# A change to a kernel

A Trainium2 kernel in raw Bass for eight cores. Each change is traced through the code before it is run; then its result is given, and at the end why.

## The inputs

From the reference program:

~~~python
kernel_name = 'mk_recurrent_d1_jaxref_2048_4adb8e'
def setup_inputs(seed: int = 0):
    np.random.seed(seed)
    _w = jnp.asarray
    def _L0_attn_setup():
        import jax, jax.numpy as jnp
        import numpy as np
        HIDDEN = 2048
        NUM_HEADS = 16
        HEAD_DIM = 128
        BLOCK_SIZE = 64
        NUM_ACTIVE_BLOCKS = 4
        NEG_INF = -1e+30
        def _block_diagonal_additive_mask(seq_len: int) -> jnp.ndarray:
            bandwidth = NUM_ACTIVE_BLOCKS // 2
            bid = jnp.arange(seq_len) // BLOCK_SIZE
            active = jnp.abs(bid[:, None] - bid[None, :]) <= bandwidth
            return jnp.where(active, 0.0, NEG_INF).astype(jnp.float32)
        key = jax.random.key(seed)
        k0, k1, k2, k3, k4 = jax.random.split(key, 5)
        B, S = (2, 2048)
        scale = 1.0 / np.sqrt(HIDDEN)
        return {'hidden_states': jax.random.normal(k0, (B, S, HIDDEN), dtype=jnp.float32), 'Wq': jax.random.normal(k1, (HIDDEN, NUM_HEADS * HEAD_DIM), dtype=jnp.float32) * scale, 'Wk': jax.random.normal(k2, (HIDDEN, NUM_HEADS * HEAD_DIM), dtype=jnp.float32) * scale, 'Wv': jax.random.normal(k3, (HIDDEN, NUM_HEADS * HEAD_DIM), dtype=jnp.float32) * scale, 'Wo': jax.random.normal(k4, (NUM_HEADS * HEAD_DIM, HIDDEN), dtype=jnp.float32) * scale}
    _L0_attn_in = _L0_attn_setup()
    def _L0_ffn_setup():
        import jax, jax.numpy as jnp
        import numpy as np
        HIDDEN = 2048
        INTER = 5632
        B, S = (2, 2048)
        def _ternary(key, shape):
            return jax.random.randint(key, shape, -1, 2).astype(jnp.float32)
        key = jax.random.key(seed)
        ks = jax.random.split(key, 7)
        x = jax.random.normal(ks[0], (B, S, HIDDEN), dtype=jnp.float32)
        gate_w = _ternary(ks[1], (INTER, HIDDEN))
        up_w = _ternary(ks[2], (INTER, HIDDEN))
        down_w = _ternary(ks[3], (HIDDEN, INTER))
        gate_s = jax.random.uniform(ks[4], (INTER,), minval=0.01, maxval=0.1, dtype=jnp.float32)
        up_s = jax.random.uniform(ks[5], (INTER,), minval=0.01, maxval=0.1, dtype=jnp.float32)
        down_s = jax.random.uniform(ks[6], (HIDDEN,), minval=0.01, maxval=0.1, dtype=jnp.float32)
        return {'x': x, 'gate_w': gate_w, 'up_w': up_w, 'down_w': down_w, 'gate_s': gate_s, 'up_s': up_s, 'down_s': down_s}
    _L0_ffn_in = _L0_ffn_setup()
    _d = {
        "L0_attn_hidden_states": _L0_attn_in["hidden_states"],
        "L0_attn_Wq": _L0_attn_in["Wq"],
        "L0_attn_Wk": _L0_attn_in["Wk"],
        "L0_attn_Wv": _L0_attn_in["Wv"],
        "L0_attn_Wo": _L0_attn_in["Wo"],
        "L0_ffn_gate_w": _L0_ffn_in["gate_w"],
        "L0_ffn_up_w": _L0_ffn_in["up_w"],
        "L0_ffn_down_w": _L0_ffn_in["down_w"],
        "L0_ffn_gate_s": _L0_ffn_in["gate_s"],
        "L0_ffn_up_s": _L0_ffn_in["up_s"],
        "L0_ffn_down_s": _L0_ffn_in["down_s"],
    }
    _x0 = _d["L0_attn_hidden_states"]
    _d["L0_attn_hidden_states"] = jax.random.normal(jax.random.fold_in(jax.random.key(seed), 1), (16, 2048, 2048), dtype=_x0.dtype)
    del _x0
    return _d
~~~

## The kernel

This version passes the check below.

~~~python
import numpy as np
import ml_dtypes
import concourse.bass as bass
import concourse.mybir as mybir
from concourse.bass_utils import run_bass_kernel_spmd
from contextlib import ExitStack
BFNP = ml_dtypes.bfloat16
F32 = mybir.dt.float32
BF16 = mybir.dt.bfloat16
AF = mybir.ActivationFunctionType
ALU = mybir.AluOpType
AX = mybir.AxisListType
S_LEN = 2048
DM = 2048
NH = 16
HD = 128
INTER = 5632
NIC = INTER // 128
BPC = 2
TOK = BPC * S_LEN
NW = 4
SCALE = float(HD) ** -0.5
NEG = -1e30
N_QKV = 256
U_WIN = 120
N_ATT = 256
R = 5
NST = 3
QT = tuple(2048 * h for h in range(4))
KT = tuple(8192 + 2048 * h for h in range(4))
VSB = (16384, 20480)
VW = (24576, 28672)
ATT = (32768, 33536)
OST = (34304, 34816)
ATTT = (35328, 36096)
LNX = (37120, 39168)
XN = tuple(41216 + 8192 * c for c in range(5))
X0 = (4096, 12288, 20480, 28672, 73984, 78080)
AOW = (0, 8192)
SIL = (36864, 37888)
XTR = (38912, 39936, 82176)
XNW = (65792, 73984)
ARENA = 83200
def hdn(ic):
    return 41216 + 1024 * ic if ic < 24 else 16384 + 1024 * (ic - 24)
def band(qb):
    t0 = max(0, 128 * qb - 128)
    t1 = min(S_LEN, 128 * qb + 256)
    w = t1 - t0
    corners = []
    if qb >= 1:
        corners.append((64, 128, 0, 64))
    if qb <= 14:
        corners.append((0, 64, w - 64, w))
    return t0, w, corners
def by_chunk(q):
    return q % 8 == 0 or q % 8 == 7
def r_qk(q, i):
    return 4 * q + i
def r_gu(w, ic, which):
    return 64 + 152 * w + 2 * ic + which
def r_dn(w, hb, k):
    return 64 + 152 * w + 88 + 4 * hb + k
def u_gu(w, ic, tc):
    return N_QKV + U_WIN * w + 2 * ic + tc
def u_dn(w, hb, tc):
    return N_QKV + U_WIN * w + 88 + 2 * hb + tc
def load_order():
    o = [("r", r_qk(0, 0)), ("v", 0, 0), ("v", 0, 1), ("r", r_qk(0, 1)), ("r", r_qk(0, 2)), ("r", r_qk(0, 3))]
    o += [("x", t) for t in range(6, 16)]
    for q in range(1, 16):
        tiles = [("x", t) for t in range(16 + 4 * (q - 3), 20 + 4 * (q - 3))] if 3 <= q <= 6 else []
        o += tiles[:1] + [("v", q, 0), ("v", q, 1)]
        for i in range(4):
            o += [("r", r_qk(q, i))] + tiles[i + 1:i + 2]
    o += [("r", r) for r in range(64, 64 + 152 * NW)]
    return o
LOADS = load_order()
POS = {item: n for n, item in enumerate(LOADS)}
CAST_NO = {item: n for n, item in enumerate(i for i in LOADS if i[0] != "x")}
def build():
    nc = bass.Bass("TRN2", target_bir_lowering=False)
    def dram(name, shape, dt, kind):
        return nc.dram_tensor(name, shape, dt, kind=kind).ap()
    x = dram("x", [TOK, DM], F32, "ExternalInput")
    xtr = dram("xtr", [16, 8, 128, 512], F32, "ExternalInput")
    wqk = dram("wqk", [16, 2, 128, 2048], F32, "ExternalInput")
    wv = dram("wv", [8, 2, 128, 2048], F32, "ExternalInput")
    gu = dram("gu", [NIC, 2, 128, 2048], F32, "ExternalInput")
    dw = dram("dw", [16, 128, INTER], F32, "ExternalInput")
    wo = dram("wo", [16, 128, 2048], F32, "ExternalInput")
    gs = dram("gs", [128, NIC], F32, "ExternalInput")
    us = dram("us", [128, NIC], F32, "ExternalInput")
    ds = dram("ds", [128, 16], F32, "ExternalInput")
    ident = dram("ident", [128, 128], BF16, "ExternalInput")
    out = dram("out", [16, 8, 128, 512], F32, "ExternalOutput")
    xn_h = dram("xn_h", [4, 512, DM], BF16, "Internal")
    xt_h = dram("xt_h", [4, 128, 8192], BF16, "Internal")
    ao_h = dram("ao_h", [8, 128, NH, 512], BF16, "Internal")
    with ExitStack() as es:
        ec = es.enter_context
        arena = ec(nc.sbuf_tensor("arena", [128, ARENA], BF16))
        ring = ec(nc.sbuf_tensor("ring", [128, R, 2048], BF16))
        stage = ec(nc.sbuf_tensor("stage", [128, NST, 2048], F32))
        ident_sb = ec(nc.sbuf_tensor("ident_sb", [128, 128], BF16))
        bn6 = [ec(nc.sbuf_tensor(f"bn6_{i}", [128, 24], F32)) for i in range(2)]
        mv = [ec(nc.sbuf_tensor(f"mv{i}", [128, 2], F32)) for i in range(2)]
        eps_t = ec(nc.sbuf_tensor("eps_t", [128, 1], F32))
        lnv = [ec(nc.sbuf_tensor(f"lnv{i}", [128, 1], F32)) for i in range(2)]
        ngm = [ec(nc.sbuf_tensor(f"ngm{i}", [128, 1], F32)) for i in range(2)]
        nmr = [ec(nc.sbuf_tensor(f"nmr{i}", [128, 1], F32)) for i in range(2)]
        rstd = [ec(nc.sbuf_tensor(f"rstd{i}", [128, 1], F32)) for i in range(2)]
        mx = ec(nc.sbuf_tensor("mx", [128, 2], F32))
        nms = ec(nc.sbuf_tensor("nms", [128, 2], F32))
        sums = ec(nc.sbuf_tensor("sums", [128, 2], F32))
        inv = ec(nc.sbuf_tensor("inv", [128, 2], F32))
        gs_sb = ec(nc.sbuf_tensor("gs_sb", [128, NIC], F32))
        us_sb = ec(nc.sbuf_tensor("us_sb", [128, NIC], F32))
        ds_sb = ec(nc.sbuf_tensor("ds_sb", [128, 16], F32))
        pu = [ec(nc.psum_tensor(f"pu{i}", [128, 512], F32)) for i in range(4)]
        ps = ec(nc.psum_tensor("ps", [128, 2, 512], F32))
        pav = ec(nc.psum_tensor("pav", [128, 512], F32))
        def semaphore(name):
            return ec(nc.semaphore(name))
        id_in = semaphore("id_in")
        c_in = semaphore("c_in")
        c_set = semaphore("c_set")
        x0_in = [semaphore(f"x0_in{i}") for i in range(6)]
        st_in = [semaphore(f"st_in{i}") for i in range(NST)]
        wcast = semaphore("wcast")
        bn_done = semaphore("bn_done")
        mv_done = semaphore("mv_done")
        ngm_done = semaphore("ngm_done")
        ln_done = semaphore("ln_done")
        rs_done = semaphore("rs_done")
        nmr_done = semaphore("nmr_done")
        xn_done = semaphore("xn_done")
        xn2_done = semaphore("xn2_done")
        x_mm = semaphore("x_mm")
        x_ev = semaphore("x_ev")
        xt_st = [semaphore(f"xt_st{i}") for i in range(4)]
        xn_st = [semaphore(f"xn_st{i}") for i in range(4)]
        xn_in = [semaphore(f"xn_in{i}") for i in range(5)]
        u_a = semaphore("u_a")
        u_b = semaphore("u_b")
        dw_rel = semaphore("dw_rel")
        ev_a = semaphore("ev_a")
        ev_v = semaphore("ev_v")
        ev_u = semaphore("ev_u")
        s_mm = semaphore("s_mm")
        s_msk = semaphore("s_msk")
        s_max = semaphore("s_max")
        s_nms = semaphore("s_nms")
        s_exp = semaphore("s_exp")
        s_inv = semaphore("s_inv")
        s_nrm = semaphore("s_nrm")
        t_in = [semaphore(f"t_in{i}") for i in range(2)]
        av_mm = semaphore("av_mm")
        av_ev = semaphore("av_ev")
        ao_st = [semaphore(f"ao_st{i}") for i in range(2)]
        xnw_in = [semaphore(f"xnw_in{i}") for i in range(2)]
        aow_in = [semaphore(f"aow_in{i}") for i in range(2)]
        xt_in = [semaphore(f"xt_in{i}") for i in range(3)]
        o_add = semaphore("o_add")
        o_st = [semaphore(f"o_st{i}") for i in range(3)]
        blk = ec(nc.Block())
        def bf(lo, n):
            return arena[:, lo:lo + n]
        def f32(lo, n):
            return arena[:, lo:lo + 2 * n].bitcast(F32)
        def wait_cast(e, item):
            e.wait_ge(wcast, CAST_NO[item] + 1)
        def wait_piece_used(e, r):
            if r < 64:
                q, i = r // 4, r % 4
                e.wait_ge(u_a, 16 * q + (12 + i if by_chunk(q) else 4 * i + 3) + 1)
                return
            w, k = (r - 64) // 152, (r - 64) % 152
            if k < 88:
                e.wait_ge((u_a, u_b)[k % 2], u_gu(w, k // 2, 1) + 1)
                return
            hb, k = (k - 88) // 4, (k - 88) % 4
            if k < 2:
                e.wait_ge(dw_rel, 2 * (16 * w + hb) + k + 1)
            else:
                e.wait_ge((u_a, u_b)[k - 2], u_dn(w, hb, 1) + 1)
        def sync_program(sp):
            def load_piece(n, item):
                slot = n % NST
                if n >= NST:
                    prev = LOADS[n - NST]
                    if prev[0] == "x" and prev[1] < 16:
                        sp.wait_ge(xn_done, prev[1] + 1)
                    elif prev[0] == "x":
                        sp.wait_ge(xn2_done, prev[1] - 15)
                    else:
                        sp.wait_ge(wcast, CAST_NO[prev] + 1)
                cols = 2048
                if item[0] == "x":
                    src = x[128 * item[1]:128 * (item[1] + 1), :]
                elif item[0] == "v":
                    src = wv[item[1] % 8, item[2]]
                elif item[1] < 64:
                    q, i = item[1] // 4, item[1] % 4
                    src = wqk[2 * (q % 8) + i // 2, i % 2]
                else:
                    k = (item[1] - 64) % 152
                    if k < 88:
                        src = gu[k // 2, k % 2]
                    elif (k - 88) % 4 == 3:
                        src = wo[(k - 88) // 4]
                    else:
                        c0 = 2048 * ((k - 88) % 4)
                        cols = min(2048, INTER - c0)
                        src = dw[(k - 88) // 4][:, c0:c0 + cols]
                sp.dma_start(out=stage[:, slot, 0:cols], in_=src).then_inc(st_in[slot], 16)
            def load_x0(t):
                sp.dma_start(out=f32(X0[t], 2048), in_=x[128 * t:128 * (t + 1), :]).then_inc(x0_in[t], 16)
            def load_xnw(w):
                for tc in range(2):
                    if w:
                        sp.wait_ge(u_b, u_dn(w - 1, 0, 0))
                    else:
                        sp.wait_ge(u_b, (128, 244)[tc])
                    if w < 2:
                        for c in range(4):
                            sp.wait_ge(xt_st[c], 128)
                        sp.dma_start(out=bf(XNW[tc], 8192), in_=xt_h[2 * w + tc]).then_inc(xnw_in[tc], 16)
                    else:
                        sp.dma_start(out=bf(XNW[tc], 8192).rearrange("p (c t) -> p c t", t=512),
                                     in_=xn_h[2 * w + tc - 4], transpose=True).then_inc(xnw_in[tc], 16)
            def load_aow(w):
                if w:
                    sp.wait_ge(u_b, u_dn(w - 1, 15, 1) + 1)
                else:
                    sp.wait_ge(s_mm, N_ATT)
                    for i in range(2):
                        sp.wait_ge(ao_st[i], 16 * 64)
                for tc in range(2):
                    sp.dma_start(out=bf(AOW[tc], 8192).rearrange("p (c t) -> p c t", t=512),
                                 in_=ao_h[2 * w + tc]).then_inc(aow_in[tc], 16)
            def load_xtr(w, hb, tc):
                n = 32 * w + 2 * hb + tc
                if n >= 3:
                    sp.wait_ge(o_st[n % 3], 16 * (n // 3))
                else:
                    sp.wait_ge(av_mm, N_ATT)
                sp.dma_start(out=f32(XTR[n % 3], 512), in_=xtr[hb, 2 * w + tc]).then_inc(xt_in[n % 3], 16)
            for t in range(4):
                load_x0(t)
                if t == 0:
                    sp.dma_start(out=ident_sb[:], in_=ident).then_inc(id_in, 16)
            for n, item in enumerate(LOADS):
                load_piece(n, item)
                if item == ("r", r_qk(0, 1)):
                    load_x0(4)
                if item == ("r", r_qk(0, 2)):
                    load_x0(5)
                if item == ("x", 15):
                    sp.dma_start(out=gs_sb[:], in_=gs).then_inc(c_in, 16)
                    sp.dma_start(out=us_sb[:], in_=us).then_inc(c_in, 16)
                    sp.dma_start(out=ds_sb[:], in_=ds).then_inc(c_in, 16)
                for w in range(NW):
                    if item == ("r", r_gu(w, 1, 1)) and w == 0:
                        load_xnw(0)
                    if item == ("r", r_gu(w, 12, 0)):
                        load_aow(w)
                    if item == ("r", r_dn(w, 3, 3)) and w < NW - 1:
                        load_xnw(w + 1)
                    for hb in range(16):
                        after = ("r", r_dn(w, hb + 1, 3)) if hb < 15 else \
                            ("r", r_gu(w + 1, 1, 1)) if w < NW - 1 else ("r", r_dn(w, 15, 3))
                        if item == after:
                            load_xtr(w, hb, 0)
                            load_xtr(w, hb, 1)
            for k in range(3):
                sp.wait_ge(o_st[k], 16 * len(range(k, 128, 3)))
        def pool_program(gp):
            for n, item in enumerate(LOADS):
                if item[0] == "x":
                    continue
                slot = n % NST
                gp.wait_ge(st_in[slot], 16 * (n // NST + 1))
                if item[0] == "v":
                    q, half = item[1], item[2]
                    if q == 1:
                        gp.wait_ge(xn_done, 4)
                    if q >= 2:
                        gp.wait_ge(u_b, 16 * (q - 1))
                    gp.tensor_copy(bf(VW[q % 2] + 2048 * half, 2048), stage[:, slot, :]).then_inc(wcast, 1)
                else:
                    r = item[1]
                    if r >= R:
                        wait_piece_used(gp, r - R)
                    k = (r - 64) % 152 - 88 if r >= 64 else -1
                    cols = 1536 if k >= 0 and k % 4 == 2 else 2048
                    gp.tensor_copy(ring[:, r % R, 0:cols], stage[:, slot, 0:cols]).then_inc(wcast, 1)
        def tensor_program(te):
            def qk_group(u):
                q, j = u // 16, u % 16
                seq = q // 8
                i, tc = (j % 4, j // 4) if by_chunk(q) else (j // 4, j % 4)
                cg = 4 * seq + tc
                if tc == 0:
                    wait_cast(te, ("r", r_qk(q, i)))
                if q % 8 == 0 and i == 0:
                    if seq == 0:
                        te.wait_ge(x_ev, 8 * (tc + 1))
                    else:
                        te.wait_ge(xn_in[cg % 5], 128)
                if u >= 2:
                    te.wait_ge(ev_a, u - 1)
                wsl = ring[:, r_qk(q, i) % R, :]
                for hc in range(16):
                    mm = te.matmul(pu[2 * (u % 2)][:], wsl[:, 128 * hc:128 * (hc + 1)],
                                   bf(XN[cg % 5] + 512 * hc, 512), start=(hc == 0), stop=(hc == 15))
                mm.then_inc(u_a, 1)
            def v_group(u):
                q, j = u // 16, u % 16
                cg = 4 * (q // 8) + j // 4
                if j == 0:
                    wait_cast(te, ("v", q, 1))
                if u >= 2:
                    te.wait_ge(ev_v, u - 1)
                for hc in range(16):
                    mm = te.matmul(pu[2 * (u % 2) + 1][:, 0:256],
                                   bf(XN[cg % 5] + 512 * hc + 128 * (j % 4), 128),
                                   bf(VW[q % 2] + 256 * hc, 256), start=(hc == 0), stop=(hc == 15))
                mm.then_inc(u_b, 1)
            def scores(a):
                q, qb = a // 16, a % 16
                t0, wd, _ = band(qb)
                if qb == 0:
                    te.wait_ge(ev_a, 16 * (q + 1))
                if a:
                    te.wait_ge(s_exp, a)
                for sl in range(2):
                    h = (2 * q + sl) % 4
                    mm = te.matmul(ps[:, sl, 0:wd], bf(QT[h] + 128 * qb, 128), bf(KT[h] + t0, wd),
                                   start=True, stop=True)
                mm.then_inc(s_mm, 1)
            def values(a):
                q, qb = a // 16, a % 16
                t0, wd, _ = band(qb)
                n = wd // 128
                if qb == 0:
                    te.wait_ge(ev_v, 16 * (q + 1))
                te.wait_ge(t_in[a % 2], 16 * (a // 2 + 1))
                if a:
                    te.wait_ge(av_ev, a)
                for sl in range(2):
                    for c in range(n):
                        mm = te.matmul(pav[:, 128 * sl:128 * (sl + 1)],
                                       bf(VSB[q % 2] + 256 * (t0 // 128 + c) + 128 * sl, 128),
                                       bf(ATTT[a % 2] + wd * sl + 128 * c, 128), start=(c == 0), stop=(c == n - 1))
                mm.then_inc(av_mm, 1)
            def gate_up(w, ic, tc, which):
                u = u_gu(w, ic, tc)
                f = u - N_QKV
                if tc == 0:
                    wait_cast(te, ("r", r_gu(w, ic, which)))
                if which == 0:
                    if ic == 0:
                        te.wait_ge(xnw_in[tc], 16 * (w + 1))
                    te.wait_ge(ev_a, u - 1)
                elif f >= 2:
                    te.wait_ge(ev_u, f - 1)
                else:
                    te.wait_ge(ev_v, N_QKV + f - 1)
                wsl = ring[:, r_gu(w, ic, which) % R, :]
                for hc in range(16):
                    mm = te.matmul(pu[2 * (u % 2) + which][:], wsl[:, 128 * hc:128 * (hc + 1)],
                                   bf(XNW[tc] + 512 * hc, 512), start=(hc == 0), stop=(hc == 15))
                mm.then_inc((u_a, u_b)[which], 1)
            def down(w, hb, tc):
                u = u_dn(w, hb, tc)
                f = u - N_QKV
                te.wait_ge(ev_a, u - 1)
                if hb == 0 and tc == 0:
                    te.wait_ge(ev_u, f - 2)
                for ic in range(NIC):
                    if tc == 0 and ic % 16 == 0:
                        wait_cast(te, ("r", r_dn(w, hb, ic // 16)))
                    if hb == 0 and tc == 0 and ic == NIC - 1:
                        te.wait_ge(ev_u, f)
                    mm = te.matmul(pu[2 * (u % 2)][:],
                                   ring[:, r_dn(w, hb, ic // 16) % R, 128 * (ic % 16):128 * (ic % 16 + 1)],
                                   bf(hdn(ic) + 512 * tc, 512), start=(ic == 0), stop=(ic == NIC - 1))
                    if tc == 1 and ic in (15, 31):
                        mm.then_inc(dw_rel, 1)
                mm.then_inc(u_a, 1)
                if tc == 0:
                    wait_cast(te, ("r", r_dn(w, hb, 3)))
                if hb == 0:
                    te.wait_ge(aow_in[tc], 16 * (w + 1))
                te.wait_ge(ev_u, f - 1)
                wsl = ring[:, r_dn(w, hb, 3) % R, :]
                for dc in range(16):
                    mm = te.matmul(pu[2 * (u % 2) + 1][:], wsl[:, 128 * dc:128 * (dc + 1)],
                                   bf(AOW[tc] + 512 * dc, 512), start=(dc == 0), stop=(dc == 15))
                mm.then_inc(u_b, 1)
            def transpose_x(t):
                te.wait_ge(xn_done, t + 1)
                for half in range(2):
                    if t:
                        te.wait_ge(x_ev, 2 * t - 1 + half)
                    for k in range(8):
                        mm = te.transpose(ps[:, half, :].bitcast(BF16)[:, 128 * k:128 * (k + 1)],
                                          bf(LNX[t % 2] + 1024 * half + 128 * k, 128), ident_sb[:])
                    mm.then_inc(x_mm, 1)
            te.wait_ge(id_in, 16)
            for t in range(4):
                transpose_x(t)
            for u in range(16):
                qk_group(u)
                v_group(u)
                for t in ((4,), (5,), (6, 7))[u] if u < 3 else (u + 5,) if u < 11 else ():
                    transpose_x(t)
            for a in range(N_ATT):
                scores(a)
                f = a - (N_ATT - 16)
                if f < 0:
                    qk_group(a + 16)
                else:
                    gate_up(0, f // 2, f % 2, 0)
                if a >= 2:
                    values(a - 2)
                if f < 0:
                    v_group(a + 16)
                else:
                    gate_up(0, f // 2, f % 2, 1)
            for w in range(NW):
                for ic in range(0 if w else 8, NIC):
                    for tc in range(2):
                        gate_up(w, ic, tc, 0)
                        if w == 0 and ic == 8:
                            values(N_ATT - 2 + tc)
                        gate_up(w, ic, tc, 1)
                for hb in range(16):
                    for tc in range(2):
                        down(w, hb, tc)
        def vector_program(ve):
            ve.memset(eps_t[:], 1e-5).then_inc(c_set, 1)
            def ln_stats(t, quarters):
                if t < 6:
                    ve.wait_ge(x0_in[t], 16)
                    tile = f32(X0[t], 2048)
                else:
                    n = POS[("x", t)]
                    ve.wait_ge(st_in[n % NST], 16 * (n // NST + 1))
                    tile = stage[:, n % NST, :]
                if t >= 2 and 0 in quarters:
                    ve.wait_ge(mv_done, t - 1)
                for c in quarters:
                    i = ve.bn_stats(bn6[t % 2][:, 6 * c:6 * (c + 1)], tile[:, 512 * c:512 * (c + 1)])
                    if c == 3:
                        i.then_inc(bn_done, 1)
                        ve.wait_ge(bn_done, t + 1)
                        if 2 <= t < 18:
                            ve.wait_ge(xn_done, t - 1)
                        elif t >= 18:
                            ve.wait_ge(xn2_done, t - 17)
                        ve.bn_aggr(mv[t % 2][:], bn6[t % 2][:]).then_inc(mv_done, 1)
                        if t < 16:
                            ve.wait_ge(mv_done, t + 1)
                            ve.tensor_scalar(ngm[t % 2][:], mv[t % 2][:, 0:1], -1.0, None,
                                             op0=ALU.mult).then_inc(ngm_done, 1)
            def ln_apply(t):
                slot = POS[("x", t)] % NST
                ve.wait_ge(rs_done, t + 1)
                if t < 18:
                    ve.wait_ge(x_mm, 32)
                else:
                    ve.wait_ge(xn_st[(t - 2) % 4], 16 * ((t - 18) // 4 + 1))
                ve.tensor_scalar(bf(LNX[t % 2], 2048), stage[:, slot, :], mv[t % 2][:, 0:1], rstd[t % 2][:, 0:1],
                                 op0=ALU.subtract, op1=ALU.mult).then_inc(xn2_done, 1)
            def move_x(t):
                for half in range(2):
                    ve.wait_ge(x_mm, 2 * t + half + 1)
                    ve.tensor_copy(
                        bf(XN[t // 4], 8192).rearrange("p (c t) -> p c t", t=512)[:, 8 * half:8 * half + 8, 128 * (t % 4):128 * (t % 4 + 1)],
                        ps[:, half, :].bitcast(BF16).rearrange("p (c t) -> p c t", t=128)).then_inc(x_ev, 1)
            def negative_max(a):
                _, wd, corners = band(a % 16)
                ve.wait_ge(s_mm, a + 1)
                for r0, r1, c0, c1 in corners:
                    m = ve.memset(ps[r0:r1, 0:2, c0:c1], NEG)
                m.then_inc(s_msk, 1)
                ve.wait_ge(s_msk, a + 1)
                ve.reduce_max(mx[:], ps[:, :, 0:wd], AX.X).then_inc(s_max, 1)
                ve.wait_ge(s_max, a + 1)
                if a:
                    ve.wait_ge(s_exp, a)
                ve.tensor_scalar(nms[:], mx[:], -SCALE, None, op0=ALU.mult).then_inc(s_nms, 1)
            def normalise(a):
                _, wd, _ = band(a % 16)
                ve.wait_ge(s_exp, a + 1)
                ve.reciprocal(inv[:], sums[:]).then_inc(s_inv, 1)
                ve.wait_ge(s_inv, a + 1)
                for sl in range(2):
                    i = ve.tensor_scalar(bf(ATT[a % 2] + wd * sl, wd), bf(ATT[a % 2] + wd * sl, wd), inv[:, sl:sl + 1],
                                         None, op0=ALU.mult)
                i.then_inc(s_nrm, 1)
            def move_av(a):
                k = (a // 2) % 2
                ve.wait_ge(av_mm, a + 1)
                if a % 2 == 0 and a >= 4:
                    ve.wait_ge(ao_st[k], 16 * (a // 4))
                ve.tensor_copy(bf(OST[k], 512).rearrange("p (s t) -> p s t", t=256)[:, :, 128 * (a % 2):128 * (a % 2 + 1)],
                               pav[:, 0:256].rearrange("p (s t) -> p s t", t=128)).then_inc(av_ev, 1)
            def hidden(w, ic, tc):
                u = u_gu(w, ic, tc)
                ve.wait_ge(u_b, u + 1)
                ve.wait_ge(ev_a, u + 1)
                if w == 0 and ic == 24 and tc == 0:
                    for i in range(2):
                        ve.wait_ge(ao_st[i], 16 * 64)
                ve.scalar_tensor_tensor(
                    bf(hdn(ic) + 512 * tc, 512), pu[2 * (u % 2) + 1][:], us_sb[:, ic:ic + 1],
                    f32(SIL[u % 2], 512), op0=ALU.mult, op1=ALU.mult).then_inc(ev_u, 1)
            ln_stats(0, range(4))
            ln_stats(1, range(4))
            ln_stats(2, range(4))
            move_x(0)
            ln_stats(3, range(4))
            for t in range(1, 4):
                move_x(t)
            ln_stats(4, range(4))
            ln_stats(5, range(4))
            for t in range(4, 16):
                if t < 14:
                    ln_stats(t + 2, range(4))
                move_x(t)
            ve.wait_ge(c_in, 48)
            for a in range(N_ATT):
                negative_max(a)
                if 16 <= a < 80 and a % 4:
                    ln_stats(16 + (a - 16) // 4, ((0,), (1,), (2, 3))[a % 4 - 1])
                if 20 <= a < 84 and a % 4 == 0:
                    ln_apply(16 + (a - 20) // 4)
                normalise(a)
                if a >= 2:
                    move_av(a - 2)
                if a >= N_ATT - 16:
                    hidden(0, (a - (N_ATT - 16)) // 2, a % 2)
            for w in range(NW):
                for ic in range(0 if w else 8, NIC):
                    for tc in range(2):
                        if w == 0 and ic == 8:
                            move_av(N_ATT - 2 + tc)
                        hidden(w, ic, tc)
                for hb in range(16):
                    for tc in range(2):
                        u = u_dn(w, hb, tc)
                        n = 32 * w + 2 * hb + tc
                        ve.wait_ge(u_b, u + 1)
                        ve.wait_ge(ev_a, u + 1)
                        ve.tensor_tensor(f32(SIL[u % 2], 512), pu[2 * (u % 2) + 1][:], f32(SIL[u % 2], 512),
                                         op=ALU.mult).then_inc(ev_u, 1)
                        ve.wait_ge(ev_u, u - N_QKV + 1)
                        ve.wait_ge(xt_in[n % 3], 16 * (n // 3 + 1))
                        ve.tensor_tensor(f32(XTR[n % 3], 512), f32(SIL[u % 2], 512), f32(XTR[n % 3], 512),
                                         op=ALU.add).then_inc(o_add, 1)
        def scalar_program(ac):
            ac.wait_ge(c_set, 1)
            def ln_root(t):
                ac.wait_ge(mv_done, t + 1)
                if t >= 2:
                    ac.wait_ge(rs_done, t - 1)
                ac.activation(lnv[t % 2][:], mv[t % 2][:, 1:2], AF.Ln, bias=eps_t[:, 0:1]).then_inc(ln_done, 1)
                ac.wait_ge(ln_done, t + 1)
                if 2 <= t < 18:
                    ac.wait_ge(xn_done, t - 1)
                elif t >= 18:
                    ac.wait_ge(xn2_done, t - 17)
                ac.activation(rstd[t % 2][:], lnv[t % 2][:], AF.Exp, scale=-0.5).then_inc(rs_done, 1)
            def normalise_x(t):
                ln_root(t)
                ac.wait_ge(rs_done, t + 1)
                ac.wait_ge(ngm_done, t + 1)
                ac.activation(nmr[t % 2][:], ngm[t % 2][:], AF.Identity, scale=rstd[t % 2][:, 0:1]).then_inc(nmr_done, 1)
                ac.wait_ge(nmr_done, t + 1)
                if t >= 2:
                    ac.wait_ge(x_mm, 2 * (t - 1))
                tile = f32(X0[t], 2048) if t < 6 else stage[:, POS[("x", t)] % NST, :]
                ac.activation(bf(LNX[t % 2], 2048), tile, AF.Identity, scale=rstd[t % 2][:, 0:1],
                              bias=nmr[t % 2][:, 0:1]).then_inc(xn_done, 1)
            def ln_store(t):
                ac.wait_ge(xn2_done, t - 15)
                ac.dma_start(out=xn_h[t // 4 - 4, 128 * (t % 4):128 * (t % 4 + 1), :],
                             in_=bf(LNX[t % 2], 2048)).then_inc(xn_st[t % 4], 16)
            def transpose_chunk(cg, e):
                if e == 0:
                    for k in range(4):
                        ac.wait_ge(xn_st[k], 16 * (cg - 3))
                    if cg >= 5:
                        ac.wait_ge(u_b, 112 + 4 * (cg - 4))
                        ac.wait_ge(xt_st[cg - 5], 128)
                ac.dma_start(out=bf(XN[cg % 5] + 1024 * e, 1024).rearrange("p (c t) -> p c t", t=512),
                             in_=xn_h[cg - 4][:, 256 * e:256 * (e + 1)], transpose=True).then_inc(xn_in[cg % 5], 16)
            def store_chunk(c, e):
                if e == 0:
                    ac.wait_ge(x_ev, 8 * (c + 1))
                ac.dma_start(out=xt_h[c][:, 1024 * e:1024 * (e + 1)],
                             in_=bf(XN[c] + 1024 * e, 1024)).then_inc(xt_st[c], 16)
            def transpose_att(a):
                _, wd, _ = band(a % 16)
                ac.wait_ge(s_nrm, a + 1)
                if a >= 2:
                    ac.wait_ge(av_mm, a - 1)
                ac.dma_start(out=bf(ATTT[a % 2], 2 * wd).rearrange("p (c t) -> p c t", t=128),
                             in_=bf(ATT[a % 2], 2 * wd), transpose=True).then_inc(t_in[a % 2], 16)
            def move_qk(u):
                q, j = u // 16, u % 16
                i, tc = (j % 4, j // 4) if by_chunk(q) else (j // 4, j % 4)
                dst = (QT, KT)[i % 2][(2 * q + i // 2) % 4] + 512 * tc
                ac.wait_ge(u_a, u + 1)
                if q >= 2:
                    ac.wait_ge(s_mm, 16 * (q - 1))
                ac.activation(bf(dst, 512), pu[2 * (u % 2)][:], AF.Copy).then_inc(ev_a, 1)
            def move_v(u):
                q, j = u // 16, u % 16
                ac.wait_ge(u_b, u + 1)
                if q >= 2:
                    ac.wait_ge(av_mm, 16 * (q - 1))
                ac.activation(bf(VSB[q % 2] + 256 * j, 256), pu[2 * (u % 2) + 1][:, 0:256],
                              AF.Copy).then_inc(ev_v, 1)
            def exponent(a):
                _, wd, _ = band(a % 16)
                ac.wait_ge(s_nms, a + 1)
                if a:
                    ac.wait_ge(s_nrm, a)
                if a >= 2:
                    ac.wait_ge(t_in[a % 2], 16 * (a // 2))
                for sl in range(2):
                    i = ac.activation(bf(ATT[a % 2] + wd * sl, wd), ps[:, sl, 0:wd], AF.Exp, scale=SCALE,
                                      bias=nms[:, sl:sl + 1], accum_out=sums[:, sl:sl + 1])
                i.then_inc(s_exp, 1)
            def ao_store(g):
                q, c = g // 8, g % 8
                ac.wait_ge(av_ev, 2 * (g + 1))
                ac.dma_start(out=ao_h[4 * (q // 8) + c // 2][:, 2 * (q % 8):2 * (q % 8) + 2, 256 * (c % 2):256 * (c % 2 + 1)],
                             in_=bf(OST[g % 2], 512).rearrange("p (s t) -> p s t", t=256)).then_inc(ao_st[g % 2], 16)
            def gate_silu(w, ic, tc):
                u = u_gu(w, ic, tc)
                f = u - N_QKV
                ac.wait_ge(u_a, u + 1)
                if f >= 2:
                    ac.wait_ge(ev_u, f - 1)
                if w and ic == 0:
                    ac.wait_ge(o_add, 32 * w - 1 + tc)
                ac.activation(f32(SIL[u % 2], 512), pu[2 * (u % 2)][:], AF.Silu,
                              scale=gs_sb[:, ic:ic + 1]).then_inc(ev_a, 1)
            for t in range(6):
                normalise_x(t)
            for u in range(16):
                move_qk(u)
                if u < 15:
                    move_v(u)
                if u < 10:
                    normalise_x(u + 6)
            for a in range(N_ATT):
                exponent(a)
                if a < N_QKV - 16:
                    move_qk(a + 16)
                else:
                    if a == N_ATT - 16:
                        ac.wait_ge(c_in, 48)
                    gate_silu(0, (a - (N_ATT - 16)) // 2, a % 2)
                transpose_att(a)
                if a < N_QKV - 15:
                    move_v(a + 15)
                if 19 <= a < 83 and a % 4 == 3:
                    ln_root(16 + (a - 19) // 4)
                if 21 <= a < 85 and a % 4 == 1:
                    ln_store(16 + (a - 21) // 4)
                if 24 <= a < 88 and a % 2 == 0:
                    store_chunk((a - 24) // 16, (a - 24) // 2 % 8)
                if 88 <= a < 96:
                    transpose_chunk(4, a - 88)
                for k in range(24):
                    if a == 101 + 11 * k // 12:
                        transpose_chunk(5 + k // 8, k % 8)
                if a % 2 == 0 and a >= 4:
                    ao_store(a // 2 - 2)
            for w in range(NW):
                for ic in range(0 if w else 8, NIC):
                    for tc in range(2):
                        gate_silu(w, ic, tc)
                    if w == 0 and ic == 8:
                        for g in (N_ATT // 2 - 2, N_ATT // 2 - 1):
                            ao_store(g)
                for hb in range(16):
                    for tc in range(2):
                        u = u_dn(w, hb, tc)
                        f = u - N_QKV
                        n = 32 * w + 2 * hb + tc
                        ac.wait_ge(u_a, u + 1)
                        if hb == 0:
                            ac.wait_ge(ev_u, f - 1)
                        else:
                            ac.wait_ge(o_add, n - 1)
                        ac.activation(f32(SIL[u % 2], 512), pu[2 * (u % 2)][:], AF.Silu,
                                      scale=ds_sb[:, hb:hb + 1]).then_inc(ev_a, 1)
                        ac.wait_ge(o_add, n + 1)
                        ac.dma_start(out=out[hb, 2 * w + tc], in_=f32(XTR[n % 3], 512)).then_inc(o_st[n % 3], 16)
        blk.tensor(tensor_program)
        blk.vector(vector_program)
        blk.scalar(scalar_program)
        blk.sync(sync_program)
        blk.gpsimd(pool_program)
    return nc
def kernel(L0_attn_hidden_states, L0_attn_Wq, L0_attn_Wk, L0_attn_Wv,
           L0_attn_Wo, L0_ffn_gate_w, L0_ffn_up_w, L0_ffn_down_w,
           L0_ffn_gate_s, L0_ffn_up_s, L0_ffn_down_s):
    def f(a):
        return np.asarray(a, dtype=np.float32)
    def c(a):
        return np.ascontiguousarray(a)
    xs = f(L0_attn_hidden_states)
    qk = np.stack([f(w).reshape(16, 128, 16, 128).transpose(2, 1, 0, 3).reshape(16, 128, 2048)
                   for w in (L0_attn_Wq, L0_attn_Wk)], axis=1)
    wv = f(L0_attn_Wv).reshape(2, 8, 128, 8, 256).transpose(3, 0, 2, 1, 4).reshape(8, 2, 128, 2048)
    gu = np.stack([f(w).reshape(NIC, 128, 16, 128).transpose(0, 3, 2, 1).reshape(NIC, 128, 2048)
                   for w in (L0_ffn_gate_w, L0_ffn_up_w)], axis=1)
    dw = f(L0_ffn_down_w).reshape(16, 128, NIC, 128).transpose(0, 3, 2, 1).reshape(16, 128, INTER)
    wo = f(L0_attn_Wo).reshape(16, 128, 16, 128).transpose(2, 1, 0, 3).reshape(16, 128, 2048)
    base = {
        "wqk": c(qk), "wv": c(wv), "gu": c(gu), "dw": c(dw), "wo": c(wo),
        "gs": c(f(L0_ffn_gate_s).reshape(NIC, 128).T),
        "us": c(f(L0_ffn_up_s).reshape(NIC, 128).T),
        "ds": c(f(L0_ffn_down_s).reshape(16, 128).T),
        "ident": np.eye(128, dtype=BFNP),
    }
    nc = build()
    in_maps = []
    for k in range(8):
        m = dict(base)
        xk = xs[BPC * k:BPC * (k + 1)].reshape(TOK, DM)
        m["x"] = c(xk)
        m["xtr"] = c(xk.reshape(8, 512, 16, 128).transpose(2, 0, 3, 1))
        in_maps.append(m)
    res = run_bass_kernel_spmd(nc, in_maps, core_ids=list(range(8)))
    shards = [r["out"].transpose(1, 3, 0, 2).reshape(BPC, S_LEN, DM) for r in res.results]
    return c(np.concatenate(shards, axis=0))
~~~

## The check

Each version is built for the chip and then run in the instruction-level simulator with its race detector on. The run must end, and the outputs must be finite and agree with the reference within bounds. A version can fail by a data race, a semaphore race, a deadlock, NaN or inf, wrong values, a read of memory that it has not written, or a refusal by the build. The simulator fills memory that was never written with NaN and refuses most reads of bytes that still belong to an earlier tile.

## Change 1, to the kernel above

~~~diff
--- before.py
+++ after.py
@@ -69,15 +69,43 @@
     o = [("r", r_qk(0, 0)), ("v", 0, 0), ("v", 0, 1), ("r", r_qk(0, 1)), ("r", r_qk(0, 2)), ("r", r_qk(0, 3))]
     o += [("x", t) for t in range(6, 16)]
     for q in range(1, 16):
-        tiles = [("x", t) for t in range(16 + 4 * (q - 3), 20 + 4 * (q - 3))] if 3 <= q <= 6 else []
-        o += tiles[:1] + [("v", q, 0), ("v", q, 1)]
-        for i in range(4):
-            o += [("r", r_qk(q, i))] + tiles[i + 1:i + 2]
+        tiles = [("x", t) for t in range(16 + 4 * (q - 3), 20 + 4 * (q - 3))]
+        if 4 <= q <= 7:
+            o += [("x", tiles[0][1] - 2), ("v", q, 0), ("x", tiles[0][1] - 1), ("v", q, 1)]
+        else:
+            o += [("v", q, 0), ("v", q, 1)]
+        pieces = [("r", r_qk(q, i)) for i in range(4)]
+        if 3 <= q <= 6:
+            o += tiles[:1] + pieces[:3] + tiles[1:2] + pieces[3:]
+        else:
+            o += pieces
     o += [("r", r) for r in range(64, 64 + 152 * NW)]
     return o
 LOADS = load_order()
 POS = {item: n for n, item in enumerate(LOADS)}
 CAST_NO = {item: n for n, item in enumerate(i for i in LOADS if i[0] != "x")}
+def slot_table():
+    slots, before, last = [], [], [-3, -2, -1]
+    for n, item in enumerate(LOADS):
+        if item[0] == "x" and item[1] >= 16:
+            k = NST - 1
+        else:
+            beside = POS[("x", 16)] - 2 <= n <= POS[("x", 31)]
+            k = min(range(NST - 1 if beside else NST), key=lambda j: last[j])
+        slots.append(k)
+        before.append(last[k])
+        last[k] = n
+    return slots, before
+SLOT, BEFORE = slot_table()
+def parts(n):
+    return 4 if POS[("v", 2, 0)] <= n < POS[("r", r_gu(0, 12, 0))] else 1
+def landed_table():
+    total, value = [0] * NST, []
+    for n in range(len(LOADS)):
+        total[SLOT[n]] += 16 * parts(n)
+        value.append(total[SLOT[n]])
+    return value
+LANDED = landed_table()
 def build():
     nc = bass.Bass("TRN2", target_bir_lowering=False)
     def dram(name, shape, dt, kind):
@@ -186,9 +214,9 @@
                 e.wait_ge((u_a, u_b)[k - 2], u_dn(w, hb, 1) + 1)
         def sync_program(sp):
             def load_piece(n, item):
-                slot = n % NST
-                if n >= NST:
-                    prev = LOADS[n - NST]
+                slot = SLOT[n]
+                if BEFORE[n] >= 0:
+                    prev = LOADS[BEFORE[n]]
                     if prev[0] == "x" and prev[1] < 16:
                         sp.wait_ge(xn_done, prev[1] + 1)
                     elif prev[0] == "x":
@@ -213,7 +241,10 @@
                         c0 = 2048 * ((k - 88) % 4)
                         cols = min(2048, INTER - c0)
                         src = dw[(k - 88) // 4][:, c0:c0 + cols]
-                sp.dma_start(out=stage[:, slot, 0:cols], in_=src).then_inc(st_in[slot], 16)
+                w = cols // parts(n)
+                for k in range(parts(n)):
+                    sp.dma_start(out=stage[:, slot, w * k:w * (k + 1)],
+                                 in_=src[:, w * k:w * (k + 1)]).then_inc(st_in[slot], 16)
             def load_x0(t):
                 sp.dma_start(out=f32(X0[t], 2048), in_=x[128 * t:128 * (t + 1), :]).then_inc(x0_in[t], 16)
             def load_xnw(w):
@@ -225,10 +256,26 @@
                     if w < 2:
                         for c in range(4):
                             sp.wait_ge(xt_st[c], 128)
-                        sp.dma_start(out=bf(XNW[tc], 8192), in_=xt_h[2 * w + tc]).then_inc(xnw_in[tc], 16)
+                        for k in range(8):
+                            sp.dma_start(out=bf(XNW[tc] + 1024 * k, 1024),
+                                         in_=xt_h[2 * w + tc][:, 1024 * k:1024 * (k + 1)]).then_inc(xnw_in[tc], 16)
                     else:
                         sp.dma_start(out=bf(XNW[tc], 8192).rearrange("p (c t) -> p c t", t=512),
                                      in_=xn_h[2 * w + tc - 4], transpose=True).then_inc(xnw_in[tc], 16)
+            def store_chunk(c, eighths):
+                sp.wait_ge(x_ev, 8 * (c + 1))
+                for e in eighths:
+                    sp.dma_start(out=xt_h[c][:, 1024 * e:1024 * (e + 1)],
+                                 in_=bf(XN[c] + 1024 * e, 1024)).then_inc(xt_st[c], 16)
+            def transpose_chunk(cg):
+                for k in range(4):
+                    sp.wait_ge(xn_st[k], 16 * (cg - 3))
+                if cg >= 5:
+                    sp.wait_ge(u_b, 112 + 4 * (cg - 4))
+                    sp.wait_ge(xt_st[cg - 5], 128)
+                for e in range(8):
+                    sp.dma_start(out=bf(XN[cg % 5] + 1024 * e, 1024).rearrange("p (c t) -> p c t", t=512),
+                                 in_=xn_h[cg - 4][:, 256 * e:256 * (e + 1)], transpose=True).then_inc(xn_in[cg % 5], 16)
             def load_aow(w):
                 if w:
                     sp.wait_ge(u_b, u_dn(w - 1, 15, 1) + 1)
@@ -246,16 +293,24 @@
                 else:
                     sp.wait_ge(av_mm, N_ATT)
                 sp.dma_start(out=f32(XTR[n % 3], 512), in_=xtr[hb, 2 * w + tc]).then_inc(xt_in[n % 3], 16)
-            for t in range(4):
+            for t in range(5):
                 load_x0(t)
                 if t == 0:
                     sp.dma_start(out=ident_sb[:], in_=ident).then_inc(id_in, 16)
             for n, item in enumerate(LOADS):
                 load_piece(n, item)
-                if item == ("r", r_qk(0, 1)):
-                    load_x0(4)
                 if item == ("r", r_qk(0, 2)):
                     load_x0(5)
+                for q in range(3, 7):
+                    if item == ("r", r_qk(q, 1)):
+                        store_chunk(q - 3, range(4))
+                    if item == ("r", r_qk(q, 3)):
+                        store_chunk(q - 3, range(4, 8))
+                if item == ("r", r_qk(7, 1)):
+                    transpose_chunk(4)
+                if item == ("r", r_qk(8, 3)):
+                    for cg in range(5, 8):
+                        transpose_chunk(cg)
                 if item == ("x", 15):
                     sp.dma_start(out=gs_sb[:], in_=gs).then_inc(c_in, 16)
                     sp.dma_start(out=us_sb[:], in_=us).then_inc(c_in, 16)
@@ -279,8 +334,8 @@
             for n, item in enumerate(LOADS):
                 if item[0] == "x":
                     continue
-                slot = n % NST
-                gp.wait_ge(st_in[slot], 16 * (n // NST + 1))
+                slot = SLOT[n]
+                gp.wait_ge(st_in[slot], LANDED[n])
                 if item[0] == "v":
                     q, half = item[1], item[2]
                     if q == 1:
@@ -361,7 +416,7 @@
                     wait_cast(te, ("r", r_gu(w, ic, which)))
                 if which == 0:
                     if ic == 0:
-                        te.wait_ge(xnw_in[tc], 16 * (w + 1))
+                        te.wait_ge(xnw_in[tc], (128, 256, 272, 288)[w])
                     te.wait_ge(ev_a, u - 1)
                 elif f >= 2:
                     te.wait_ge(ev_u, f - 1)
@@ -409,12 +464,13 @@
                                           bf(LNX[t % 2] + 1024 * half + 128 * k, 128), ident_sb[:])
                     mm.then_inc(x_mm, 1)
             te.wait_ge(id_in, 16)
-            for t in range(4):
+            for t in range(5):
                 transpose_x(t)
+            wait_cast(te, ("v", 0, 1))
             for u in range(16):
                 qk_group(u)
                 v_group(u)
-                for t in ((4,), (5,), (6, 7))[u] if u < 3 else (u + 5,) if u < 11 else ():
+                for t in ((), (), (5,), (6, 7))[u] if u < 4 else (u + 4,) if u < 12 else ():
                     transpose_x(t)
             for a in range(N_ATT):
                 scores(a)
@@ -447,8 +503,8 @@
                     tile = f32(X0[t], 2048)
                 else:
                     n = POS[("x", t)]
-                    ve.wait_ge(st_in[n % NST], 16 * (n // NST + 1))
-                    tile = stage[:, n % NST, :]
+                    ve.wait_ge(st_in[SLOT[n]], LANDED[n])
+                    tile = stage[:, SLOT[n], :]
                 if t >= 2 and 0 in quarters:
                     ve.wait_ge(mv_done, t - 1)
                 for c in quarters:
@@ -466,7 +522,7 @@
                             ve.tensor_scalar(ngm[t % 2][:], mv[t % 2][:, 0:1], -1.0, None,
                                              op0=ALU.mult).then_inc(ngm_done, 1)
             def ln_apply(t):
-                slot = POS[("x", t)] % NST
+                slot = SLOT[POS[("x", t)]]
                 ve.wait_ge(rs_done, t + 1)
                 if t < 18:
                     ve.wait_ge(x_mm, 32)
@@ -526,16 +582,17 @@
             for t in range(1, 4):
                 move_x(t)
             ln_stats(4, range(4))
+            move_x(4)
             ln_stats(5, range(4))
-            for t in range(4, 16):
-                if t < 14:
-                    ln_stats(t + 2, range(4))
+            for t in range(5, 16):
+                if t < 15:
+                    ln_stats(t + 1, range(4))
                 move_x(t)
             ve.wait_ge(c_in, 48)
             for a in range(N_ATT):
                 negative_max(a)
-                if 16 <= a < 80 and a % 4:
-                    ln_stats(16 + (a - 16) // 4, ((0,), (1,), (2, 3))[a % 4 - 1])
+                if 16 <= a < 80 and a % 4 >= 2:
+                    ln_stats(16 + (a - 16) // 4, ((0, 1), (2, 3))[a % 4 - 2])
                 if 20 <= a < 84 and a % 4 == 0:
                     ln_apply(16 + (a - 20) // 4)
                 normalise(a)
@@ -582,27 +639,13 @@
                 ac.wait_ge(nmr_done, t + 1)
                 if t >= 2:
                     ac.wait_ge(x_mm, 2 * (t - 1))
-                tile = f32(X0[t], 2048) if t < 6 else stage[:, POS[("x", t)] % NST, :]
+                tile = f32(X0[t], 2048) if t < 6 else stage[:, SLOT[POS[("x", t)]], :]
                 ac.activation(bf(LNX[t % 2], 2048), tile, AF.Identity, scale=rstd[t % 2][:, 0:1],
                               bias=nmr[t % 2][:, 0:1]).then_inc(xn_done, 1)
             def ln_store(t):
                 ac.wait_ge(xn2_done, t - 15)
                 ac.dma_start(out=xn_h[t // 4 - 4, 128 * (t % 4):128 * (t % 4 + 1), :],
                              in_=bf(LNX[t % 2], 2048)).then_inc(xn_st[t % 4], 16)
-            def transpose_chunk(cg, e):
-                if e == 0:
-                    for k in range(4):
-                        ac.wait_ge(xn_st[k], 16 * (cg - 3))
-                    if cg >= 5:
-                        ac.wait_ge(u_b, 112 + 4 * (cg - 4))
-                        ac.wait_ge(xt_st[cg - 5], 128)
-                ac.dma_start(out=bf(XN[cg % 5] + 1024 * e, 1024).rearrange("p (c t) -> p c t", t=512),
-                             in_=xn_h[cg - 4][:, 256 * e:256 * (e + 1)], transpose=True).then_inc(xn_in[cg % 5], 16)
-            def store_chunk(c, e):
-                if e == 0:
-                    ac.wait_ge(x_ev, 8 * (c + 1))
-                ac.dma_start(out=xt_h[c][:, 1024 * e:1024 * (e + 1)],
-                             in_=bf(XN[c] + 1024 * e, 1024)).then_inc(xt_st[c], 16)
             def transpose_att(a):
                 _, wd, _ = band(a % 16)
                 ac.wait_ge(s_nrm, a + 1)
@@ -651,14 +694,18 @@
                     ac.wait_ge(o_add, 32 * w - 1 + tc)
                 ac.activation(f32(SIL[u % 2], 512), pu[2 * (u % 2)][:], AF.Silu,
                               scale=gs_sb[:, ic:ic + 1]).then_inc(ev_a, 1)
-            for t in range(6):
+            for t in range(5):
                 normalise_x(t)
             for u in range(16):
                 move_qk(u)
+                if u == 3:
+                    normalise_x(7)
                 if u < 15:
                     move_v(u)
-                if u < 10:
-                    normalise_x(u + 6)
+                if u in (1, 2):
+                    normalise_x(u + 4)
+                if 3 <= u < 11:
+                    normalise_x(u + 5)
             for a in range(N_ATT):
                 exponent(a)
                 if a < N_QKV - 16:
@@ -674,13 +721,6 @@
                     ln_root(16 + (a - 19) // 4)
                 if 21 <= a < 85 and a % 4 == 1:
                     ln_store(16 + (a - 21) // 4)
-                if 24 <= a < 88 and a % 2 == 0:
-                    store_chunk((a - 24) // 16, (a - 24) // 2 % 8)
-                if 88 <= a < 96:
-                    transpose_chunk(4, a - 88)
-                for k in range(24):
-                    if a == 101 + 11 * k // 12:
-                        transpose_chunk(5 + k // 8, k % 8)
                 if a % 2 == 0 and a >= 4:
                     ao_store(a // 2 - 2)
             for w in range(NW):
~~~

### Trace

1. Diff in order.
 - `load_order`: x tiles 16..31 move to new places in q=3..7.
 - `slot_table`, `parts`, `landed_table`: explicit stage slots, 4-way split loads, cumulative `st_in` targets.
 - `load_piece`: `SLOT`, `BEFORE`, and 1 or 4 DMAs.
 - `load_xnw`: 8 DMAs for w<2; TE targets become (128, 256, 272, 288).
 - `store_chunk` and `transpose_chunk` move from ACT to SP, touching XN, `xt_h`, `xn_h`, `xt_st`, `xn_in`.
 - `load_x0(4)` moves earlier; TE transposes, ACT `normalise_x` and DVE `ln_stats`/`move_x` are reordered.
 - `ln_stats` for t>=16 runs in two calls, at a%4 = 2 and 3.

2. Is every x tile loaded once? q=3 gives x16, x17. q=4 gives x18, x19, x20, x21. q=6 ends with x28, x29, and q=7 gives x30, x31. Together with 6..15, no tile is lost or doubled.

3. Slots. n=0..27 rotate 0,1,2, so x15 (n=15) is slot 0 and r_qk(2,3) (n=27) is slot 0. POS[x16]=30, so `beside` begins at n=28: v(3,0) takes slot 1, v(3,1) slot 0, x16 slot 2 with BEFORE=26, which is r_qk(2,2). Until x31 the other pieces alternate 1,0. v(7,1) takes slot 0, r_qk(7,0) slot 1, and r_qk(7,1) slot 2 behind x31. Every reload waits for its true predecessor: `xn_done`, `xn2_done` >= prev-15, or `wcast`.

4. Can a partial load meet a consumer's wait? Each split load adds 4*16=64 to `st_in[slot]`, and `LANDED[n]` is the full sum after load n. The Trainium skill's DMA page warns that two transfers sharing a semaphore can fill each other's count. Here the target is the sum of all parts, and the next load on that slot is issued only after the consumer finished, so nothing later can supply the count. 2048/4=512 columns tile the row exactly; the range ends before any 1536-column dw piece.

5. Startup. TE runs T0..T4, then T5 after u=2, T6 and T7 after u=3, T8 after u=4, through T15 after u=11. `qk_group(4)` needs `x_ev` 16 (T7), u=8 needs 24 (T11 after u=7), u=12 needs 32 (T15 after u=11). All precede their use in TE order.

6. Does ACT hold TE back in a cycle? `normalise_x(5)` follows move_v(1), `normalise_x(6)` follows move_v(2), and `normalise_x(7)` comes between move_qk(3) and move_v(3). T5 waits `xn_done` 6 after v_group(2): met. normalise 7 needs `mv_done` 8 and `x_mm` 12. DVE order is ln_stats(6), move 5, ln_stats(7), move 6; move 5 needs only T5, and bn_aggr(7) needs `xn_done` 6. v_group(3) needs `ev_v` 2, already given. normalise 8 needs `x_mm` 14, which is T6, issued after v_group(3). normalise 9 sits behind move_qk(4), needing `x_ev` 16 from move 7, and ln_stats(8) before that needs `xn_done` 7. No cycle; t=15 has the same distances, normalise 15 at u=10.

7. Stage in startup: x9 reuses x6's slot after `xn_done` 7, and ln_stats(9) precedes move 8. normalise 6 does not wait for x9. X0[4] (73984..78080) is loaded before anything else uses it; its later overlap XN[4] is first written by chunk 4, long after SP waited for `xn_done` past 5. X0[5] still loads before normalise 5.

8. Does in-order SP starve the scores loop? First trip: x16 waits for r_qk(2,2) cast, and v(3,1) waits for piece 11's cast, needing piece 6 used, `u_a` 28, at a=11. DVE wants x16 at a=18. x17 waits `xn2_done` 1, applied at a=20, wanted at a=22. x18: a=24, wanted 26. x19: a=28, x20: a=32, wanted 34. While SP sits before x20, all q=3 pieces and both v(4) halves have been loaded, enough for u<=63 once cast. Pool's v(4) cast needs `u_b` 48 at a=31, available. Middle trip q=5 is the same shifted by 32, except that x24 waits for x23 applied at a=48.

9. Last trip: x30 waits for x29 applied at a=72, x31 for a=76, r_qk(7,1) for x31 applied at a=80. r_qk(7,1) is wanted at u=113, a=97. Chunk 4 then needs tiles 16..19 stored, which is long past.

10. `transpose_chunk(5..7)` follows r_qk(8,3) and waits `u_b` 116, 120, 124, so SP stalls until v_group(123) at a=107. TE to that point needs pieces 28..31 and v(7), all loaded earlier. Chunk 5 is needed at u=132, a=116. v(9) is needed only at a=128. No deadlock.

11. Waits carried over. `store_chunk` keeps `x_ev` 8(c+1). Overwriting XN[0] keeps `xt_st[0]` 128 and `u_b` 116; q=7 is chunk-first, so groups 112..115 were its last users, and TE's QK group precedes the V group. TE's `xn_in` 128 equals 8*16. The later `load_xnw(2)` read of `xn_h` now follows SP's own `xn_st` waits.

12. `load_xnw`: 8*16=128, then 256, then single transposes 272 and 288: matches the TE tuple. w=1 is issued after `u_b` shows TE past w=0 gates, so no mixed counts. Offsets XNW+1024k cover 8192.

13. ln_stats in two calls: `0 in quarters` holds for (0, 1), and c==3 falls at a%4=3, before ACT's `ln_root` at that same a needs `mv_done`. `ln_apply` uses the same slot 2.

14. Are two transpose streams in flight? ACT's `transpose_att(a)` continues every a, while SP now transposes chunk 4 near a=80 and chunks 5..7 near a=100..108. `t_in` and `xn_in` do not order one stream after the other. The Trainium skill says transposes in flight from SP and ACT can silently corrupt both destinations with normal completion. That is a real fault on the chip. The byte ranges are disjoint: ATT/ATTT lie at 32768..36864 and XN at 41216 up. In the byte-level checks described, no access pair conflicts; whether the simulator models the crossbar is not shown.

15. Weighing. Counts, slots, wait orders and addresses close. The only fault found is the overlap of step 14, a chip hazard between disjoint operands that an address-based race check need not report. The riskiest new ordinary access is chunk 5's write of XN[0], closed by `sp.wait_ge(u_b, 112 + 4 * (cg - 4))` with `xt_st`. A pass in the simulator is the likelier forecast; if it fails, the crossbar overlap is the first suspect, as a race report or wrong values.

Verdict before the run: it passes the check (chance of passing: 70 in 100).

### Result

The version failed with a data race.

~~~text
RaceCondition: Serialization hazard (transpose DMA then transpose DMA): the earlier instruction completes at semaphore $149 >= 656 and engine SP has only waited for $149 >= 624 when the current instruction issues; two descriptor streams (different issuing engines or SWDGE queues) may have crossbar transposes in flight at the same time. On trn2 both complete with status ok while whole source rows can land in the wrong columns of both destinations. Make that engine wait for the value the earlier instruction completes at, its full completion count: a smaller count, or waiting only until the earlier instruction has issued, is not enough.
Earlier instruction:
I-40208 : ACT DmaTransposeAnt out=[dt.bfloat16@arena_set+35328:[[83200, 128], [128, 4], [1, 128]]] in=[dt.bfloat16@arena_set+32768:[[83200, 128], [1, 512]]] tile_src_rows=16 tile_src_cols=128  update:S[t_in0]+=16
Current instruction:
I-44799 :  SP DmaTransposeAnt out=[dt.bfloat16@arena_set+73984:[[83200, 128], [512, 2], [1, 512]]] in=[dt.bfloat16@xn_h_set:[[2048, 512], [1, 256]]] tile_src_rows=16 tile_src_cols=128  update:S[xn_in4]+=16
~~~

## Trying a fix

Step 14 found this. The earlier ACT transpose, `update:S[t_in0]+=16`, completes at 656, so it is `transpose_att(80)`; SP's 624 covers a=76. Its chunk 4 write at 73984 runs unserialised. Chunks 5..7 share the slip. Issuing all four from ACT restores one stream without cross-waits.

~~~diff
--- before.py
+++ after.py
@@ -268,13 +268,4 @@
                     sp.dma_start(out=xt_h[c][:, 1024 * e:1024 * (e + 1)],
                                  in_=bf(XN[c] + 1024 * e, 1024)).then_inc(xt_st[c], 16)
-            def transpose_chunk(cg):
-                for k in range(4):
-                    sp.wait_ge(xn_st[k], 16 * (cg - 3))
-                if cg >= 5:
-                    sp.wait_ge(u_b, 112 + 4 * (cg - 4))
-                    sp.wait_ge(xt_st[cg - 5], 128)
-                for e in range(8):
-                    sp.dma_start(out=bf(XN[cg % 5] + 1024 * e, 1024).rearrange("p (c t) -> p c t", t=512),
-                                 in_=xn_h[cg - 4][:, 256 * e:256 * (e + 1)], transpose=True).then_inc(xn_in[cg % 5], 16)
             def load_aow(w):
                 if w:
@@ -307,9 +298,4 @@
                     if item == ("r", r_qk(q, 3)):
                         store_chunk(q - 3, range(4, 8))
-                if item == ("r", r_qk(7, 1)):
-                    transpose_chunk(4)
-                if item == ("r", r_qk(8, 3)):
-                    for cg in range(5, 8):
-                        transpose_chunk(cg)
                 if item == ("x", 15):
                     sp.dma_start(out=gs_sb[:], in_=gs).then_inc(c_in, 16)
@@ -647,4 +633,13 @@
                 ac.dma_start(out=xn_h[t // 4 - 4, 128 * (t % 4):128 * (t % 4 + 1), :],
                              in_=bf(LNX[t % 2], 2048)).then_inc(xn_st[t % 4], 16)
+            def transpose_chunk(cg, e):
+                if e == 0:
+                    for k in range(4):
+                        ac.wait_ge(xn_st[k], 16 * (cg - 3))
+                    if cg >= 5:
+                        ac.wait_ge(u_b, 112 + 4 * (cg - 4))
+                        ac.wait_ge(xt_st[cg - 5], 128)
+                ac.dma_start(out=bf(XN[cg % 5] + 1024 * e, 1024).rearrange("p (c t) -> p c t", t=512),
+                             in_=xn_h[cg - 4][:, 256 * e:256 * (e + 1)], transpose=True).then_inc(xn_in[cg % 5], 16)
             def transpose_att(a):
                 _, wd, _ = band(a % 16)
@@ -722,4 +717,9 @@
                 if 21 <= a < 85 and a % 4 == 1:
                     ln_store(16 + (a - 21) // 4)
+                if 88 <= a < 96:
+                    transpose_chunk(4, a - 88)
+                for k in range(24):
+                    if a == 101 + 11 * k // 12:
+                        transpose_chunk(5 + k // 8, k % 8)
                 if a % 2 == 0 and a >= 4:
                     ao_store(a // 2 - 2)
~~~

All transposes of the scores loop now come from ACT, and SP's `load_xnw(2)` still follows them through TE's waits on `t_in`, `xn_in` and `u_b`. Chunk 5 starts at a=101 with `u_b` 116 already given; the last piece at a=122 precedes the need at u=140, a=124. The `xt_st` counts now come from SP, which stores those chunks earlier. A later fault in the split loads could still be hidden, but their counts close. Chance of passing: 88 in 100.

The patched version passed the check.

The pass confirms that keeping `transpose_chunk` on ACT clears the report and that no second fault stopped this run; the patched version was not run on a chip. It cures the fault by restoring one stream and adds no wait. Given up is the move of the 32 chunk transposes to SP; `store_chunk` and the split loads stay there. The call and schedule hunks were only run together. TE itself has no wait on `u_b`: it waits on `t_in` and `xn_in`, and SP's wait on `u_b` puts `load_xnw(2)` behind those waits. The other cure that the rule allows, waits for full completion counts in both directions, was not tried.

## Why change 1 failed

The decider is the rule, in both the message and the Trainium skill's DMA page, that crossbar transposes from SP and from ACT must not be in flight together, even on disjoint bytes: the later stream must wait for the earlier one's full completion count. Before the change, ACT issued both kinds of transpose.

On a chip the skill page reports silent corruption of both destinations, so harm is possible there too.

The trace in hindsight. Step 14 found the fault: "`t_in` and `xn_in` do not order one stream after the other". It then set it aside with "whether the simulator models the crossbar is not shown", and step 15 called it a hazard that "an address-based race check need not report". Nothing printed before the run says that the detector looks at addresses only. The skill page's explicit rule on transposing streams should have set the forecast to a failure. Step 15's statement that the wait orders close is therefore false: SP had no wait for the full count of the ACT transpose in the message.

The diff showed it: the removed block issued `ac.dma_start(..., transpose=True)`, on the same engine as `transpose_att`, and the new one issues `sp.dma_start`. SP's only transposes in the original kernel, in `load_xnw(w)` for w >= 2, come after `sp.wait_ge(u_b, u_dn(w - 1, 0, 0))`, by which point TE has waited for the attention and chunk transposes.

Step 11 listed the waits carried over but not the lost same-engine stream. The pass of the patched version, which keeps the slot numbers, the load counts and the `xnw_in` targets, agrees with steps 3, 4 and 12 on them.

To carry over. When a transposing DMA moves to another issuing engine, list every transpose the old engine still issues. Each that may still be in flight needs a wait for its full completion count, made directly or through another engine's wait, before the first one on the new engine. Where the old engine goes on transposing afterwards, the order is needed in that direction too. Disjoint addresses do not excuse the overlap.
